# A change to a kernel

A Trainium2 kernel in raw Bass. Each change is traced through the code before it is run; then its result is given, and at the end why.

## The inputs

From the reference program:

~~~python
kernel_name = 'mk_decoder_preln_d2_seqx_r4_3b2358'
~~~

The reference program's inputs, by name, type and shape:

~~~text
x: float32 [16, 112, 512]
ctx_2048: float32 [16, 375, 512]
mask_BxSx4224_bf0: bool [16, 112, 1056]
L0_attn_weight_qkv: float32 [768, 512]
L0_attn_weight_proj: float32 [512, 512]
L0_xattn_ln_w: float32 [512]
L0_xattn_ln_b: float32 [512]
L0_xattn_wq: float32 [2048, 512]
L0_xattn_wq_scale: float32 []
L0_xattn_q_in_scale: float32 [512]
L0_xattn_wqx: float32 [2048, 512]
L0_xattn_wqx_scale: float32 []
L0_xattn_qx_in_scale: float32 [512]
L0_xattn_wk: float32 [1024, 512]
L0_xattn_wk_scale: float32 []
L0_xattn_k_in_scale: float32 [512]
L0_xattn_wv: float32 [1024, 512]
L0_xattn_wv_scale: float32 []
L0_xattn_v_in_scale: float32 [512]
L0_xattn_w_kv_x: float32 [2048, 512]
L0_xattn_qln_w: float32 [128]
L0_xattn_qln_b: float32 [128]
L0_xattn_kln_w: float32 [128]
L0_xattn_kln_b: float32 [128]
L0_xattn_qxln_w: float32 [128]
L0_xattn_qxln_b: float32 [128]
L0_xattn_kxln_w: float32 [128]
L0_xattn_kxln_b: float32 [128]
L0_xattn_wproj: float32 [512, 4096]
L0_xattn_proj_w_scale: float32 []
L0_xattn_proj_in_scale: float32 []
L0_xattn_proj_smooth: float32 [4096]
L0_ffn_gate_w: float32 [512, 8]
L0_ffn_w1: float32 [8, 512, 448]
L0_ffn_w2: float32 [8, 448, 512]
L0_ffn_w3: float32 [8, 512, 448]
L0_ffn_sw1: float32 [512, 448]
L0_ffn_sw2: float32 [448, 512]
L0_ffn_sw3: float32 [512, 448]
L0_ffn_expert_bias: float32 [8]
L1_attn_Wq: float32 [512, 512]
L1_attn_bq: float32 [512]
L1_attn_Wk: float32 [512, 512]
L1_attn_bk: float32 [512]
L1_attn_Wv: float32 [512, 512]
L1_attn_bv: float32 [512]
L1_attn_Wo: float32 [512, 512]
L1_attn_bo: float32 [512]
L1_xattn_wq: float32 [512, 512]
L1_xattn_wk: float32 [512, 512]
L1_xattn_wv: float32 [512, 512]
L1_xattn_wo: float32 [512, 512]
L1_ffn_W_up: float32 [2048, 512]
L1_ffn_W_gate: float32 [2048, 512]
L1_ffn_W_down: float32 [512, 2048]
~~~

## The kernel

This version passes the check below. Parts that the changes do not touch are left out, as marked.

~~~python
from contextlib import ExitStack
import concourse.bass as bass
from concourse import mybir
from concourse.alu_op_type import AluOpType as ALU
F32 = mybir.dt.float32
F32R = mybir.dt.float32r
BF16 = mybir.dt.bfloat16
U16 = mybir.dt.uint16
I32 = mybir.dt.int32
ACT = mybir.ActivationFunctionType
AX = mybir.AxisListType
P = 128
B = 16
S = 112
D = 512
DC = D // P
# ... lines 17 to 19 left out
def wait(eng, sem, value):
    if isinstance(value, int) and value <= 0:
        return
    eng.wait_ge(sem, value)
# ... lines 24 to 58 left out
    def sb(self, ctx, name, shape, dt):
        return ctx.enter_context(self.nc.sbuf_tensor(name, shape, dt))
# ... lines 61 to 90 left out
def grouped_attention(k, x, following, raw, zT, mask, yrow, ahead):
    nc, ps = k.nc, k.ps
    T, GROUP = S, 4
    wq, wk, wv, wo = following.parts()
    bias_cols, bias_o = following.bias_cols, following.bias_o
    scale = 32.0 ** -0.5
# ... lines 97 to 102 left out
    with ExitStack() as ctx:
        def sb(n, shape, dt=F32):
            return k.sb(ctx, f"a1_{n}", shape, dt)
# ... lines 106 to 134 left out
        def _(pe):
# ... lines 136 to 141 left out
            def project_unit(n):
                g, part, m = n // 8, (wq, wk)[n % 8 // 4], n % 4
# ... lines 144 to 188 left out
            def project_out(t):
                pe.wait_ge(s["out_low"], t + 2)
                pe.wait_ge(s["unit_taken"], min(2 * t + 11, 32))
                wait(pe, s["x_done"], t)
                for c in range(DC):
                    mm = product(pe, ps[6][0:T, :], [h[:, c, :] for h in oT], [h[:, c, :] for h in wo],
                                 c == 0, c == DC - 1)
                mm.then_inc(s["y_in_psum"], 1)
# ... lines 197 to 231 left out
        def _(act):
# ... lines 233 to 238 left out
            def take_unit(n):
# ... lines 240 to 242 left out
                act.activation(out[:, g % 2, m, :], ps[unit_bank(n)][:, 0:GROUP * T], ACT.Identity, scale=by,
                               bias=bias_cols[:, col:col + 1]).then_inc(s["unit_taken"], 1)
# ... lines 245 to 247 left out
            def exponential(t, r):
                act.wait_ge(s["minus_max"], 4 * t + r + 1)
                for c in range(4):
                    op = act.activation(prob[:, t % 2, r, c, :], prob[:, t % 2, r, c, :], ACT.Exp,
                                        bias=neg_max[:, r, c:c + 1], accum_out=total[:, r, c:c + 1])
# ... lines 253 to 256 left out
            def out_high(t):
                act.wait_ge(s["outT_in_psum"], t + 1)
                act.activation(oT[0][:], tiled(7), ACT.Copy).then_inc(s["out_high"], 1)
# ... lines 260 to 300 left out
        def _(dve):
            def normalise(b):
                wait(dve, s["zT_in_psum"], b - 1)
                if b >= READY:
                    dve.wait_ge(s["first_rooted"], 1 if b < 8 else 2 if b < LATE else 3)
                dve.tensor_scalar(z[:, b % 2], x[:, b, :], k.mean_var[0:T, b, 0:1], k.rstd[0:T, b:b + 1],
                                  ALU.subtract, ALU.mult).then_inc(s["z_ready"], 1)
# ... lines 308 to 328 left out
            def z_low(b):
                dve.wait_ge(s["z_high"], b + 1)
                high = zT[0][:, b // GROUP % 2, :, of_batch(b)]
                dve.tensor_tensor(zT[1][:, b // GROUP % 2, :, of_batch(b)], tiled(z_bank(b)), high.bitcast(F32),
                                  ALU.subtract).then_inc(s["z_low"], 1)
            def tops(t):
                dve.wait_ge(s["scores_in_psum"], t + 1)
                wait(dve, s["probsT_in_psum"], 4 * (t - 1))
                for r in range(4):
                    dve.tensor_tensor(prob[:, t % 2, r], tiled(r)[0:T], mask[:, None, :].to_broadcast([T, 4, T]),
                                      ALU.add).then_inc(s["scores_masked"], 1)
                    dve.wait_ge(s["scores_masked"], 4 * t + r + 1)
                    dve.tensor_reduce(neg_max[:, r], prob[:, t % 2, r], AX.X, ALU.max, negate=True)\
                        .then_inc(s["minus_max"], 1)
# ... lines 343 to 349 left out
            def add_out(t):
                dve.wait_ge(s["y_in_psum"], t + 2)
                dve.wait_ge(s["x_biased"], t + 1)
                dve.tensor_tensor(x[:, t, :], ps[6][0:T, :], x[:, t, :], ALU.add).then_inc(s["x_done"], 1)
# ... lines 354 to 402 left out
        def _(pool):
            def divide(t):
                for r in range(4):
                    pool.wait_ge(s["inverse_ready"], 2 * t + r // 2 + 1)
                    pool.tensor_tensor(prob[:, t % 2, r], prob[:, t % 2, r],
                                       inverse[:, r, :, None].to_broadcast([T, 4, T]), ALU.mult).then_inc(s["probs_ready"], 1)
# ... lines 409 to 445 left out
LN_W, LN_B = 22, 26
# ... lines 447 to 450 left out
HALF_HEADS = 8
FP8_MAX = 448.0
NT = S * B // P
# ... lines 454 to 467 left out
class HalfWeights:
    def __init__(self, k, raw, high, low, raw_scale, proj_scale):
        self.k, self.raw, self.high, self.low = k, raw, high, low
        self.raw_scale, self.proj_scale = raw_scale, proj_scale
# ... lines 472 to 475 left out
        self.scaled = [piece for piece in self.by_pool if self.scale_of(*piece) is not None]
    def on_dve(self, half, i):
        return i in QS or half < 2 or (half == 2 and i not in OS)
    def scale_of(self, half, i):
        if i in OS:
            return self.proj_scale[:]
# ... lines 482 to 484 left out
        return self.raw_scale[:, kind, i % DC:i % DC + 1]
# ... lines 486 to 488 left out
    def scale_raw(self, act, half, which):
        for i in which:
            raw = piece_of(*self.raw, i)
            act.wait_ge(self.k.weight_landed[i], 16 * (half + 1))
            act.activation(raw, raw, ACT.Copy, scale=self.scale_of(half, i)).then_inc(self.k.piece_scaled, 1)
    def round_high(self, act, half, which):
        for i in which:
            raw, out, scale = piece_of(*self.raw, i), piece_of(*self.high, i), self.scale_of(half, i)
            act.wait_ge(self.k.weight_landed[i], 16 * (half + 1))
            if (half, i) in self.scaled:
                act.wait_ge(self.k.piece_scaled, self.scaled.index((half, i)) + 1)
                scale = None
            act.activation(out, raw, ACT.Copy, scale=1.0 if scale is None else scale).then_inc(self.k.piece_high, 1)
# ... lines 502 to 506 left out
    def low_by_dve(self, dve, half, which):
        for i in which:
            scale = self.scale_of(half, i)
            dve.wait_ge(self.k.piece_high, self.every.index((half, i)) + 1)
            dve.scalar_tensor_tensor(out=piece_of(*self.low, i), in0=piece_of(*self.raw, i),
                                     scalar=1.0 if scale is None else scale, in1=piece_of(*self.high, i).bitcast(F32),
                                     op0=ALU.mult, op1=ALU.subtract).then_inc(self.k.piece_low_dve, 1)
    def wait_low(self, eng, half, which):
        piece = (half, max(which))
        if self.on_dve(*piece):
            eng.wait_ge(self.k.piece_low_dve, self.by_dve.index(piece) + 1)
        else:
# ... lines 519 to 525 stand in the diff
    w, wo = weights.high
    w_low, wo_low = weights.low
    xq_raw, ctx_raw = arriving
    wq, wk, wv = ([w[:, :, a:b], w_low[:, :, a:b]] for a, b in ((0, 1024), (1024, 1536), (1536, 2048)))
    wo_parts = [w_ for w_ in (wo[:], wo_low[:])]
    STEPS = 2 * B
    KT, KN = (1, S) if own else (3, KEYS // 3)
    NK = KT * KN
    H, GR = HALF_HEADS, HALF_HEADS // 2
# ... lines 535 to 538 left out
    U = 2 + 2 * KT
# ... lines 540 to 546 left out
    NV = 3 if own else 1
    NQ = min(NV, 2)
    names = ("xq_ready", "xv_ready", "ctx_high", "ctx_low", "unit_in_psum", "stat", "centre", "vareps",
             "rooted", "normed", "v_ready", "turned_in_psum", "turned_ready", "scores_in_psum", "minus_max", "exp_done",
# ... lines 551 to 553 left out
    with ExitStack() as ctx:
        def sb(n, shape, dt=F32):
            return k.sb(ctx, f"{name}_{n}", shape, dt)
        xq = sb("xq", [P, NV, DC, S], F32R)
# ... lines 558 to 575 left out
        scaled = sb("scaled", [P, H, S])
        clipped = probT_rows[:, 0].rearrange("p j a t -> p (j a t)").bitcast(BF16).rearrange("p (h t) -> p h t", t=S) \
            if own else sb("clipped", [P, H, S], BF16)[:]
        magic = sb("magic", [P, H, S], BF16)
# ... lines 580 to 614 left out
        def _(sp):
# ... lines 616 to 630 left out
            if own:
                weights.load(sp, pieces[0], OS)
                sp.wait_ge(k.x_stored, 16 * NT)
                sp.dma_start(x[:], x1.rearrange("b s d -> s b d")).then_inc(s["x_landed"], 16)
# ... lines 635 to 660 left out
        def _(pool):
            def root(b, n):
                rows = unit_rows(n)
                pool.wait_ge(s["centre"], 4 * (LU * b + n + 1))
                pool.tensor_tensor(ve[0:rows, n, :], mv[0:rows, n, :, 1], k.eps[0:rows, 0:4], ALU.add)\
                    .then_inc(s["vareps"], 1)
                pool.wait_ge(s["vareps"], LU * b + n + 1)
                pool.tensor_tensor(rstd[0:rows, n, :], ve[0:rows, n, :], k.half[0:rows, 0:4], ALU.pow)\
                    .then_inc(s["rooted"], 1)
# ... lines 670 to 674 left out
            def step(g, one_more, base=0):
                at = g % B if isinstance(g, int) else None
# ... lines 677 to 690 left out
        def _(pe):
# ... lines 692 to 725 left out
            def turn(b):
# ... lines 727 to 734 left out
                for n, groups in enumerate(KG):
                    for i, g in enumerate(groups):
                        for j in range(KT):
                            at = (i * KT + j) * KN
                            mm = pe.transpose(ps[TBANK[2 + n]][:, at:at + KN], kn[:, j, g, :], k.ident[0:KN, 0:KN])
                    mm.then_inc(s["turned_in_psum"], 1)
            def project_out(b):
                pe.wait_ge(s["cat_rounded"], b + 1)
                for h in range(H):
                    if isinstance(b, int) and b % B == 0 and h % 2 == 0:
                        weights.wait_low(pe, half_of(b), OS[h // 2:h // 2 + 1])
                    mm = product(pe, ps[Y_BANK][0:S, :], [catq[:, h, :]], [part[:, h, :] for part in wo_parts],
                                 h == 0, h == H - 1)
                mm.then_inc(s["y_in_psum"], 1)
# ... lines 749 to 758 left out
            def turn_probs(b, t):
# ... lines 760 to 765 left out
                for i in range(HS):
                    for j in range(KT):
                        at = (i * KT + j) * S
# ... lines 769 to 771 left out
            def weigh_values(b, pair):
# ... lines 773 to 779 left out
                at = (pair % 2) * 2 * S
# ... lines 781 to 830 left out
        def _(act):
# ... lines 832 to 856 left out
            def take_turned(b):
                for n in range(TG):
                    act.wait_ge(s["turned_in_psum"], TG * b + n + 1)
                    if n < 2:
                        out = qT[:, 4 * n:4 * n + 4, :].rearrange("p h t -> p (h t)")
                        at = ln_q
                    else:
                        out = kT[:, KG[n - 2][0]:KG[n - 2][-1] + 1, :].rearrange("p g t -> p (g t)")
                        at = ln_k
                    act.activation(out, ps[TBANK[n]][:, 0:out.shape[1]], ACT.Identity, scale=head_ln[:, at:at + 1],
                                   bias=head_ln[:, at + 1:at + 2]).then_inc(s["turned_ready"], 1)
            def exponential(b, t):
# ... lines 869 to 871 left out
                for i in range(HS):
                    h = HS * t + i
                    op = act.activation(prob[:, t % SLOTS, i, :], score_bank(t)[0:S, i * NK:(i + 1) * NK], ACT.Exp,
                                        bias=neg_max[:, h:h + 1], accum_out=total[:, h:h + 1])
# ... lines 876 to 885 left out
            def step(b, one_more, base=0):
                at = b % B if isinstance(b, int) else None
# ... lines 888 to 934 left out
        def _(dve):
# ... lines 936 to 939 left out
            def measure(b, n):
                rows = unit_rows(n)
                dve.wait_ge(s["unit_in_psum"], U * b + n + 1)
                for h in range(4):
                    dve.bn_stats(stats[0:rows, n, h, :], unit_bank(n)[0:rows, h * P:(h + 1) * P]).then_inc(s["stat"], 1)
# ... lines 945 to 950 left out
            def normalise(b, n):
                rows = unit_rows(n)
                if n == 0:
                    wait(dve, s["turned_in_psum"], TG * b)
                dve.wait_ge(s["rooted"], LU * b + n + 1)
                for h in range(4):
                    out = qn[:, 4 * n + h, :] if n < 2 else kn[:, n - 2, h, :]
                    op = dve.tensor_scalar(out, unit_bank(n)[0:rows, h * P:(h + 1) * P], mv[0:rows, n, h, 0:1],
                                           rstd[0:rows, n, h:h + 1], ALU.subtract, ALU.mult)
                op.then_inc(s["normed"], 1)
# ... lines 961 to 994 left out
            def add_out(b, base=0):
                dve.wait_ge(s["y_in_psum"], b + 1)
                if own and isinstance(b, int) and b == 0:
                    dve.wait_ge(s["x_landed"], 16)
                rows = x[:, bass.ds(sequence(b, base), 1), :].rearrange("p b d -> p (b d)")
                dve.tensor_tensor(rows, ps[Y_BANK][0:S, :], rows, ALU.add).then_inc(s["x_done"], 1)
            def step(b, one_more, base=0):
                first = isinstance(b, int) and b == 0
                at = b % B if isinstance(b, int) else None
# ... lines 1004 to 1093 left out
UP_COLS = DC * HID
# ... lines 1095 to 1108 left out
CHUNKS = {chunk(part, j): (part, j) for j in range(SETS) for part in "UGD"}
# ... lines 1110 to 1127 left out
class SecondWeights:
# ... lines 1129 to 1135 left out
    def parts(self):
        numbers = {c: n for n, c in FOLLOWING.items()}
        return [(self.high_of(numbers[c]), self.low_of(numbers[c])) for c in "qkvo"]
def expert_layer(k, x, io, wt, raw, yrow, following):
    nc, ps = k.nc, k.ps
    E = EXPERTS
# ... lines 1142 to 1164 left out
    def spent(eng, n):
        if n < 0:
            return
        part, j = CHUNKS[n]
# ... lines 1169 to 1171 left out
        def sb(n, shape, dt=F32):
            return k.sb(ctx, f"moe_{n}", shape, dt)
# ... lines 1174 to 1183 left out
        bias = sb("bias", [S, E])
# ... lines 1185 to 1195 left out
        before = sb("before", [S, S])
# ... lines 1197 to 1493 left out
            def measure(g):
                for b in range(4 * g, 4 * g + 4):
                    dve.bn_stats(stats[:, b, :], x[:, b, :]).then_inc(s["stat"], 1)
                for b in range(4 * g, 4 * g + 4):
                    dve.wait_ge(s["stat"], b + 1)
                    dve.bn_aggr(k.mean_var[0:S, b, :], stats[:, b, :]).then_inc(s["centre"], 1)
                dve.wait_ge(s["centre"], 4 * g + 4)
                dve.tensor_scalar(ve[:, 4 * g:4 * g + 4], k.mean_var[0:S, 4 * g:4 * g + 4, 1], EPS, None, ALU.add)\
                    .then_inc(s["vareps"], 1)
            def normalise(b):
                dve.wait_ge(s["rooted"], b // 4 + 1)
                if b >= 8:
                    dve.wait_ge(s["rzT_in_psum"], b - 7)
                    dve.wait_ge(z_stored[b % 8], 16)
                dve.tensor_scalar(side[:, b % 8, :], x[:, b, :], k.mean_var[0:S, b, 0:1], k.rstd[0:S, b:b + 1],
                                  ALU.subtract, ALU.mult).then_inc(s["z_ready"], 1)
            def z_low(b):
                dve.wait_ge(s["z_high"], b + 1)
                dve.tensor_tensor(by_group(b // 4, 1)[:, :, b % 4, :],
                                  ps[b % 4][:, 0:DC * S].rearrange("p (c t) -> p c t", t=S),
                                  by_group(b // 4, 0)[:, :, b % 4, :].bitcast(F32), ALU.subtract).then_inc(s["z_low"], 1)
# ... lines 1515 to 1539 left out
            def scale_rows(n):
                c, b = n % 2, n // 2
                if n < 8:
                    dve.wait_ge(z_stored[n % 8], 32)
                else:
                    dve.wait_ge(scattered[n % 8], 16 * (n // 8))
                dve.tensor_scalar(side[:, n % 8, :], x[:, b, :], k.mean_var[0:S, b, 0:1], scaled_by[:, c, b:b + 1],
                                  ALU.subtract, ALU.mult).then_inc(s["scaled"], 1)
# ... lines 1548 to 1680 left out
def wide_attention_layer(k, x, io, stream, magnitudes):
# ... lines 1682 to 1691 left out
    with ExitStack() as ctx:
        def sb(n, shape, dt=F32):
            return k.sb(ctx, f"wide_{n}", shape, dt)
        weights = [[sb(f"w{n}{i}", [P, DC, D], F32R) for i in range(2)] for n in "qkvo"]
        wq, wk, wv, wo = weights
# ... lines 1697 to 1724 left out
        def _(sp):
# ... lines 1726 to 1736 left out
            for m in range(MLP_SLOTS):
                at = (1 + m) * MLP_COLS
# ... lines 1739 to 1756 left out
        def _(pe):
# ... lines 1758 to 1778 left out
            def project_out(b):
                wait(pe, s["x_done"], b)
                pe.wait_ge(s["out_low"], b + 1)
                for c in range(DC):
                    mm = product(pe, ps[7][0:S, :], [h[:, c, :] for h in oT], [h[:, c, :] for h in wo],
                                 c == 0, c == DC - 1)
                mm.then_inc(s["y_in_psum"], 1)
# ... lines 1786 to 1849 left out
        def _(act):
# ... lines 1851 to 1864 left out
                act.activation(qT[0][:], tiled(4), ACT.Copy).then_inc(s["q_ready"], 1)
# ... lines 1866 to 1879 left out
            def out_high(b):
                act.wait_ge(s["outT_in_psum"], b + 1)
                act.activation(oT[0][:], tiled(6), ACT.Copy).then_inc(s["out_high"], 1)
# ... lines 1883 to 1925 left out
        def _(dve):
# ... lines 1927 to 1931 left out
            def normalise(b):
                wait(dve, s["zT_in_psum"], b)
                dve.tensor_scalar(z[:], x[:, b, :], k.mean_var[0:S, b, 0:1], k.rstd[0:S, bass.ts(b, 1)],
                                  ALU.subtract, ALU.mult).then_inc(s["z_ready"], 1)
            def z_low(b):
                dve.wait_ge(s["z_high"], b + 1)
                dve.tensor_tensor(zT[1][:], tiled(6), zT[0][:].bitcast(F32), ALU.subtract).then_inc(s["z_low"], 1)
# ... lines 1939 to 1963 left out
            def add_out(b):
                dve.wait_ge(s["y_in_psum"], b + 1)
                dve.tensor_tensor(x[:, b, :], ps[7][0:S, :], x[:, b, :], ALU.add).then_inc(s["x_done"], 1)
# ... lines 1967 to 2020 left out
MLP_COLS = 3 * D
MLP_SLOTS = 4
def ternary_mlp_layer(k, x, io, stream, magnitudes):
    nc, ps = k.nc, k.ps
    GB = 4
    G = B // GB
# ... lines 2027 to 2031 left out
    with ExitStack() as ctx:
# ... lines 2033 to 2050 left out
        def raw(m, n):
            at = (1 + m % MLP_SLOTS) * MLP_COLS + n * D
# ... lines 2053 to 2122 left out
        def _(dve):
            def normalise(g, j):
                b = GB * g + j
                wait(dve, s["zT_in_psum"], GB * (g - 1) + j + 1)
                dve.tensor_scalar(z[:, j, :], x[:, b, :], k.mean_var[0:S, b, 0:1], k.rstd[0:S, bass.ts(b, 1)],
                                  ALU.subtract, ALU.mult).then_inc(s["z_ready"], 1)
            def z_low(g):
                for j in range(GB):
                    dve.wait_ge(s["z_high"], GB * g + j + 1)
                    dve.tensor_tensor(zT[1][:, :, j, :], ps[j][:, 0:DC * S].rearrange("p (c t) -> p c t", t=S),
                                      zT[0][:, :, j, :].bitcast(F32), ALU.subtract).then_inc(s["z_low"], 1)
# ... lines 2134 to 2143 left out
            def step(g, one_more):
# ... lines 2145 to 2149 left out
                for m in range(MC):
# ... lines 2151 to 2155 left out
                    if one_more and MC - 6 <= m < MC - 6 + GB:
                        normalise(g + 1, m - MC + 6)
                    dve.wait_ge(s["gate_in_psum"], n + 1)
                    dve.wait_ge(s["silu_ready"], n + 1)
                    dve.scalar_tensor_tensor(out=h[:, m % 2, :], in0=ps[2 + m % 2][:, 0:N], scalar=neg_scale[:, 1:2],
                                             in1=silu[:, m % 2, :], op0=ALU.mult, op1=ALU.mult).then_inc(s["h_ready"], 1)
                low(MC - 1)
                if one_more:
                    z_low(g + 1)
                dve.wait_ge(s["y_in_psum"], MC * g + MC)
                for j in range(GB):
                    dve.scalar_tensor_tensor(out=x[:, GB * g + j, :], in0=ps[4 + j][0:S, :], scalar=neg_scale[0:S, 2:3],
                                             in1=x[:, GB * g + j, :], op0=ALU.mult, op1=ALU.add).then_inc(s["x_done"], 1)
            dve.tensor_reduce(one[:], magnitudes[:], AX.X, ALU.add).then_inc(s["sum_ready"], 1)
            for j in range(GB):
                normalise(0, j)
            dve.wait_ge(s["total_in_psum"], 1)
            dve.tensor_scalar(mean[:], ps[7][:, 0:3], 1.0 / (D * HIDDEN), 1e-8, ALU.mult, ALU.add)\
                .then_inc(s["mean_ready"], 1)
            dve.wait_ge(s["mean_ready"], 1)
            dve.tensor_scalar(neg_scale[:], mean[:], -1.0, None, ALU.mult).then_inc(s["scale_ready"], 1)
            dve.tensor_scalar(half[:, 0, :], mean[:], 0.5, None, ALU.mult).then_inc(s["scale_ready"], 1)
            dve.tensor_scalar(half[:, 1, :], mean[:], -0.5, None, ALU.mult).then_inc(s["scale_ready"], 1)
            dve.wait_ge(s["scale_ready"], 3)
            sign(0)
            z_low(0)
# ... lines 2182 to 2184 left out
        def _(sp):
            for m in range(MLP_SLOTS, MC):
                sp.wait_ge(s["sign"], 3 * (m - MLP_SLOTS) + 3)
                at = (1 + m % MLP_SLOTS) * MLP_COLS
                sp.dma_start(stream[:, at:at + MLP_COLS], io["L1f"][m]).then_inc(landed[m % MLP_SLOTS], 16)
# ... lines 2190 to 2193 left out
    k.next_stage()
NEAR = 2 * B
# ... lines 2196 to 2202 stand in the diff
    row_landed = [k.sem(f"open_row_landed{i}") for i in range(len(ROW_PARTS))]
    pieces = [(io["L0_qkv"], w, a) for a in range(0, 3072, 1024)] + [(io["L0_proj"], wo, a) for a in (0, 1024)]
# ... lines 2205 to 2207 left out
    with ExitStack() as ctx:
# ... lines 2209 to 2213 left out
        def _(sp):
            rows = io["x_by_position"].rearrange("(t p) d -> p t d", p=P)
            for i, (a, b) in enumerate(ROW_PARTS):
                sp.dma_start(xt[:, a:b, :], rows[:, a:b, :]).then_inc(row_landed[i], 16)
            for i, (src, dst, a) in enumerate(pieces):
                sp.dma_start(raw[:, i, :], src[:, a:a + 1024]).then_inc(landed[i], 16)
            sp.dma_start(cols[:], io["L0x_columns"]).then_inc(s["cols_landed"], 16)
        @block.gpsimd
        def _(pool):
            pool.memset(mask[:], 0.0).then_inc(s["made"], 1)
            pool.memset(zeros[:], 0.0).then_inc(s["made"], 1)
            pool.memset(ident16[:], 0.0).then_inc(s["made"], 1)
            pool.wait_ge(s["made"], 3)
            pool.affine_select(out=ident16[:], in_=ident16[:], compare_op=ALU.not_equal, fill=1.0, base=0,
# ... lines 2228 to 2244 left out
        def _(dve):
            dve.wait_ge(s["masked"], 3)
            for j in range(4):
                near = slice(NEAR * j, NEAR * j + NEAR)
                dve.tensor_copy(mask4[near].rearrange("p (c t) -> p c t", t=NEAR),
                                mask[near, None, near].to_broadcast([NEAR, 4, NEAR]))
            for i, (a, b) in enumerate(ROW_PARTS):
                dve.wait_ge(row_landed[i], 16)
                for t in range(a, b):
                    dve.bn_stats(stats[:, t, :], xt[:, t, :]).then_inc(s["stat"], 1)
# ... lines 2255 to 2264 left out
            dve.reciprocal(in_inverse[:], cols[:, IN_SCALE:IN_SCALE + 16]).then_inc(s["products"], 1)
            dve.tensor_tensor(raw_scale[:], cols[:, IN_SCALE:IN_SCALE + 16].rearrange("p (v c) -> p v c", c=DC),
                              cols[:, W_SCALE:W_SCALE + 4, None].to_broadcast([P, 4, DC]), ALU.mult)\
                .then_inc(s["products"], 1)
            dve.reciprocal(smooth_inverse[:], cols[:, SMOOTH:SMOOTH + 32]).then_inc(s["products"], 1)
# ... lines 2270 to 2291 stand in the diff
            return k.sb(ctx, f"a0_{n}", shape, dt)
        z, q, zT, prob, probT = in_place
# ... lines 2294 to 2300 left out
        stats = sb("stats", [T, 6])
        mv = sb("mv", [T, NT, 2])
# ... lines 2303 to 2309 stand in the diff
        shifted = sb("shifted", [P, 4, DC * T])
        near_scores = k.banks[:, 0:4, 0:4 * NEAR]
# ... lines 2312 to 2314 left out
        def part(w, c, cols):
            return [h[:, c, cols] for h in w]
# ... lines 2317 to 2323 left out
        def _(sp):
            def store_inputs(t):
                sp.wait_ge(s["rounded"], 4 * t + 4)
                sp.dma_start(io["xq_dram"][:, :, t, :], xq_cross[:, t % 2]).then_inc(k.xq_stored[t % 2], 16)
            sp.dma_start(k.zs_dram.rearrange("(t p) d -> p t d", p=P),
                         zeros[:, None, :].to_broadcast([P, SPARSE, D])).then_inc(s["cleared"], 16)
            for which in (QS, KS, VS):
                weights.load(sp, weight_pieces(io, 0), which)
            for t in range(NT):
                sp.wait_ge(s["x_done"], t + 1)
                sp.dma_start(x1[:, 8 * t:8 * t + 8, :].rearrange("b s d -> s b d"), xt[:, t, :]).then_inc(k.x_stored, 16)
                if t >= 2:
                    store_inputs(t - 2)
            store_inputs(NT - 2)
            store_inputs(NT - 1)
# ... lines 2339 to 2359 stand in the diff
                pe.wait_ge(s["z_ready"], t + 1)
                wait(pe, s["kv_taken"], t)
# ... lines 2362 to 2364 left out
            def project_qkv(t):
                pe.wait_ge(s["z_low"], t + 1)
                wait(pe, s["k_ready"], t)
                for bank, cols, sem in ((4, slice(0, D), "q_in_psum"), (5, slice(D, D + 2 * P), "kv_in_psum")):
                    for c in range(DC):
                        mm = product(pe, ps[bank][:, 0:cols.stop - cols.start], part(zT, c, slice(0, T)),
                                     part(wqkv, c, cols), c == 0, c == DC - 1)
# ... lines 2372 to 2378 stand in the diff
            def transpose_k(t):
                pe.wait_ge(s["kv_taken"], t + 1)
                pe.transpose(ps[4][:, 0:T], kv[:, t % 3, 0:P], k.ident[:]).then_inc(s["kT_in_psum"], 1)
            def scores(t):
                pe.wait_ge(s["q_ready"], t + 1)
                pe.wait_ge(s["k_ready"], t + 1)
                wait(pe, s["out_low"], t - 1)
                for r in range(4):
                    pe.matmul(ps[r][:, 0:4 * NEAR], ident16[:], mask4[:], start=True, stop=False)
# ... lines 2388 to 2392 left out
            def project_out(t):
                pe.wait_ge(s["out_low"], t + 1)
                wait(pe, s["x_done"], t)
                for c in range(DC):
                    mm = product(pe, ps[7], part(oT, c, slice(0, T)), part(wo, c, slice(0, D)), c == 0, c == DC - 1)
                mm.then_inc(s["y_in_psum"], 1)
            def weigh_values(t):
# ... lines 2400 to 2404 left out
                        mm = pe.matmul(ps[j][strip(r), 0:4 * NEAR], kv[strip(j), t % 3, P + 32 * r:P + 32 * r + 32],
                                       probT[strip(j), t % 2, r].rearrange("p c t -> p (c t)"), start=True, stop=True)
# ... lines 2407 to 2414 stand in the diff
            transpose_z(0)
            project_qkv(0)
            transpose_q(0)
# ... lines 2418 to 2436 stand in the diff
        def _(act):
            def z_high(t):
                act.wait_ge(s["zT_in_psum"], t + 1)
                act.activation(zT[0][:], tiled(5), ACT.Copy).then_inc(s["z_high"], 1)
            def take_q(t):
                act.wait_ge(s["q_in_psum"], t + 1)
                act.activation(q[:], ps[4], ACT.Copy, scale=32.0 ** -0.5).then_inc(s["q_taken"], 1)
# ... lines 2444 to 2447 left out
            def take_qT(t):
                act.wait_ge(s["qT_in_psum"], t + 1)
                act.activation(qT[:], tiled(6), ACT.Copy).then_inc(s["q_ready"], 1)
# ... lines 2451 to 2459 stand in the diff
                op.then_inc(s["exp_done"], 1)
# ... lines 2461 to 2474 stand in the diff
            take_qT(0)
# ... lines 2476 to 2497 stand in the diff
                wait(dve, s["zT_in_psum"], t)
                dve.tensor_scalar(z[:], xt[:, t, :], k.mean_var[:, t, 0:1], k.rstd[:, t:t + 1],
                                  ALU.subtract, ALU.mult).then_inc(s["z_ready"], 1)
# ... lines 2501 to 2514 stand in the diff
                    .then_inc(s["divided"], 1)
# ... lines 2516 to 2519 left out
            def out_low(t):
                dve.wait_ge(s["out_high"], t + 1)
                dve.tensor_tensor(in_strips(oT[1]), heads_of_strips(), in_strips(oT[0]).bitcast(F32), ALU.subtract)\
                    .then_inc(s["out_low"], 1)
            def add_out(t):
                dve.wait_ge(s["y_in_psum"], t + 1)
                dve.tensor_tensor(xt[:, t, :], ps[7], xt[:, t, :], ALU.add).then_inc(s["x_done"], 1)
            def measure(t):
                dve.wait_ge(s["x_done"], t + 1)
                dve.bn_stats(stats[:], xt[:, t, :]).then_inc(s["stat"], 1)
                dve.wait_ge(s["stat"], t + 1)
                dve.bn_aggr(mv[:, t, :], stats[:]).then_inc(s["centre"], 1)
                dve.wait_ge(s["centre"], t + 1)
                dve.tensor_scalar(ve[:, t:t + 1], mv[:, t, 1:2], 1.0 + EPS, EPS * EPS, ALU.mult, ALU.add)\
                    .then_inc(s["vareps"], 1)
            def normalise_twice(t):
                dve.wait_ge(s["rooted"], t + 1)
                if t == 0:
                    dve.wait_ge(s["cleared"], 16)
                wait(dve, s["z2T_in_psum"], t)
                dve.tensor_scalar(z2[:], xt[:, t, :], mv[:, t, 0:1], rstd[:, t:t + 1], ALU.subtract, ALU.mult)\
                    .then_inc(s["z2_ready"], 1)
# ... lines 2542 to 2548 stand in the diff
                dve.tensor_scalar(flat(magic[:]).bitcast(U16), yt.bitcast(U16), 0x7F80, 0x7F80,
                                  ALU.bitwise_and, ALU.bitwise_and).then_inc(s["exponent"], 1)
                dve.wait_ge(s["exponent"], t + 1)
                dve.tensor_scalar(flat(magic[:]), flat(magic[:]), 2.0 ** -6, 1.5 * 2.0 ** 20, ALU.max, ALU.mult)\
# ... lines 2553 to 2561 stand in the diff
                        wait(dve, k.xq_stored[t % 2], 16 * (t // 2))
                        out = xq_cross[:, t % 2].rearrange("p b (c s) -> p c b s", s=8)
                    dve.tensor_tensor(out,
                                      shifted[:, v].rearrange("p (c b s) -> p c b s", b=B, s=8),
                                      magic[:, v].rearrange("p (c b s) -> p c b s", b=B, s=8),
                                      ALU.subtract).then_inc(s["rounded"], 1)
# ... lines 2568 to 2595 stand in the diff
    return raw, k.sb(ctx, f"{name}_low", shape, F32R)
def decoder(nc, io):
    with ExitStack() as top:
        k = Core(nc, top)
        constants(k)
        x1 = nc.dram_tensor("x_after_L0_attention", (B, S, D), F32, kind="Internal").ap()
        xq_dram = nc.dram_tensor("L0_quantised_inputs", (P, B, NT, DC * 8), BF16, kind="Internal").ap()
        io["xq_dram"] = xq_dram
        k.zs_dram = nc.dram_tensor("expert_rows", (SPARSE * SLOT, D), F32, kind="Internal").ap()
# ... lines 2605 to 2612 stand in the diff
                a0_qkv = [k.sb(place, f"a0_qkv{i}", [P, DC, 768], F32R) for i in range(2)]
                z, q = (k.sb(place, f"a0_{n}", [P, D], F32) for n in ("z", "q"))
# ... lines 2615 to 2618 left out
            w = k.sb(cross, "w", [P, DC, 2048], F32R)
            wo = k.sb(cross, "wo", [P, HALF_HEADS, D], F32R)
            wo_raw, wo_low = raw_and_low(k, cross, "wo", [P, HALF_HEADS, D])
            weights = HalfWeights(k, (w_raw, wo_raw), (w, wo), (w_low, wo_low), products_of[0], products_of[4])
            with ExitStack() as place:
                cross_inputs = (k.sb(place, "cross_xq_raw", [P, DC * S], BF16), k.sb(place, "cross_ctx_raw", [P, DC, KEYS], F32))
            with ExitStack() as ctx:
                xq = k.sb(ctx, "xq_self", [P, 3, B, DC, S], BF16)
                with ExitStack() as first:
                    mask4 = k.sb(first, "a0_mask4", [P, 4 * NEAR], BF16)
                    ident16 = k.sb(first, "a0_ident16", [P, P], BF16)
                    zeros = k.sb(first, "a0_zeros", [P, D], F32)
                    with ExitStack() as stage:
                        mask = k.sb(stage, "a0_mask", [P, P], F32)
# ... lines 2633 to 2639 stand in the diff
                k.sb(ctx, "cross_xq_place", [P, DC * S], BF16)
                k.sb(ctx, "cross_ctx_place", [P, DC, KEYS], F32)
                normed_attention(k, "cross", x, x1, xq_dram, io, "cross", weights, cross_inputs, products_of)
# ... lines 2643 to 2711 left out
    io = {n: nc.dram_tensor(f"in_{n}", v.shape, _mybir.dt.from_np(v.dtype), kind="ExternalInput").ap()
          for n, v in lay.items()}
# ... lines 2714 to 2718 left out
~~~

## The check

Each version is built for the chip and then run in the instruction-level simulator with its race detector on. The run must end, and the outputs must be finite and agree with the reference within bounds. A version can fail by a data race, a semaphore race, a deadlock, NaN or inf, wrong values, a read of memory that it has not written, or a refusal by the build. The simulator fills memory that was never written with NaN and refuses most reads of bytes that still belong to an earlier tile.

## Change 1, to the kernel above

~~~diff
--- before.py
+++ after.py
@@ -519,7 +519,7 @@
             eng.wait_ge(self.k.piece_low_pool, self.by_pool.index(piece) + 1)
 def normed_attention(k, name, x, x1, inputs, io, phase, weights, arriving, products_of):
     nc, ps = k.nc, k.ps
-    raw_scale, in_inverse, ln_cols, smooth_inverse, proj_scale, head_ln = products_of
+    raw_scale, in_inverse, in_affine, smooth_inverse, proj_scale, head_ln = products_of
     own = phase == "self"
     ln_q, ln_k = (0, 2) if own else (4, 6)
     base_half = 0 if own else 2
@@ -2196,7 +2196,7 @@
 ROW_PARTS = [(0, 4), (4, 8), (8, 12), (12, 14)]
 def open_first_layer(k, io, place, xt, w, wo, mask, mask4, ident16, zeros, cols, products_of):
     nc = k.nc
-    raw_scale, in_inverse, ln_cols, smooth_inverse, proj_scale, head_ln = products_of
+    raw_scale, in_inverse, in_affine, smooth_inverse, proj_scale, head_ln = products_of
     names = ("cols_landed", "weight_high", "weight_low", "stat", "centre", "vareps", "rooted", "made", "masked",
              "products", "squared")
     s = {n: k.sem(f"open_{n}") for n in names}
@@ -2270,22 +2270,25 @@
             dve.tensor_tensor(proj_scale[:], cols[:, PROJ_SCALE:PROJ_SCALE + 1],
                               cols[:, PROJ_SCALE + 1:PROJ_SCALE + 2], ALU.mult).then_inc(s["products"], 1)
             dve.tensor_copy(head_ln[:], cols[:, HEAD_LN:HEAD_LN + 8]).then_inc(s["products"], 1)
-            dve.tensor_copy(ln_cols[:], cols[:, LN_W:LN_W + 2 * DC]).then_inc(s["products"], 1)
-            dve.wait_ge(s["products"], 6)
+            dve.wait_ge(s["products"], 1)
+            for part, at in zip(in_affine, (LN_W, LN_W + DC)):
+                dve.tensor_tensor(part[:], in_inverse[:].rearrange("p (v c) -> p v c", c=DC),
+                                  cols[:, None, at:at + DC].to_broadcast([P, 4, DC]), ALU.mult).then_inc(s["products"], 1)
+            dve.wait_ge(s["products"], 7)
             for n in (0, 4):
                 dve.tensor_scalar(head_ln[:, n:n + 2], head_ln[:, n:n + 2], P ** -0.5, None, ALU.mult)\
                     .then_inc(s["squared"], 1)
             dve.wait_ge(s["squared"], 2)
             dve.wait_ge(s["weight_low"], len(pieces))
     k.next_stage()
-def first_layer(k, io, weights, in_place, xt, x1, xq, wqkv, wo, mask4, ident16, in_inverse, ln_cols, zeros):
+def first_layer(k, io, weights, in_place, xt, x1, xq, wqkv, wo, mask4, ident16, in_affine, zeros):
     nc, ps = k.nc, k.ps
     T = P
     names = ("z_ready", "zT_in_psum", "z_high", "z_low", "q_in_psum", "kv_in_psum", "q_taken", "kv_taken",
              "qT_in_psum", "kT_in_psum", "q_ready", "k_ready", "scores_in_psum", "minus_max", "exp_done",
              "scores_turned", "inverse_ready", "divided", "probsT_ready", "outT_in_psum", "out_high",
              "out_low", "y_in_psum", "x_done", "cleared", "stat", "centre", "vareps", "rooted",
-             "z2_ready", "z2T_in_psum", "z2T_taken", "scaled", "clipped", "exponent", "magic", "shifted", "rounded")
+             "z2_ready", "z2T_in_psum", "scaled", "clipped", "exponent", "magic", "shifted", "rounded")
     s = {n: k.sem(f"a0_{n}") for n in names}
     with ExitStack() as ctx:
         def sb(n, shape, dt=F32):
@@ -2303,7 +2306,6 @@
         ve = sb("ve", [T, NT])
         rstd = sb("rstd", [T, NT])
         z2 = zeros
-        z2T = sb("z2T", [P, DC, T])
         y = sb("y", [P, 2, 4, DC * T], BF16)
         xq_cross = sb("xq_cross", [P, 2, B, DC * 8], BF16)
         magic = sb("magic", [P, 4, DC * T], BF16)
@@ -2339,21 +2341,11 @@
             sp.wait_ge(s["cleared"], 16)
         @block.gpsimd
         def _(pool):
-            def scale_rows(t):
-                pool.wait_ge(s["z2T_taken"], t + 1)
-                wait(pool, s["shifted"], t - 1)
-                pool.tensor_tensor(y[:, t % 2].rearrange("p v (c t) -> p v c t", c=DC),
-                                   z2T[:, None, :, :].to_broadcast([P, 4, DC, T]),
-                                   in_inverse[:].rearrange("p (v c) -> p v c", c=DC)[:, :, :, None]
-                                   .to_broadcast([P, 4, DC, T]), ALU.mult).then_inc(s["scaled"], 1)
             def root(t):
                 pool.wait_ge(s["vareps"], t + 1)
                 pool.tensor_tensor(rstd[:, t:t + 1], ve[:, t:t + 1], k.half[:, 0:1], ALU.pow).then_inc(s["rooted"], 1)
-            root(0)
-            for t in range(1, NT):
+            for t in range(NT):
                 root(t)
-                scale_rows(t - 1)
-            scale_rows(NT - 1)
         @block.tensor
         def _(pe):
             def transpose_z(t):
@@ -2372,7 +2364,7 @@
                     mm.then_inc(s[sem], 1)
             def transpose_q(t):
                 pe.wait_ge(s["q_taken"], t + 1)
-                wait(pe, s["z2T_taken"], t - 4)
+                wait(pe, s["scaled"], 4 * (t - 3))
                 for c in range(DC):
                     mm = pe.transpose(tiled(6)[:, c, :], q[:, c * P:(c + 1) * P], k.ident[:])
                 mm.then_inc(s["qT_in_psum"], 1)
@@ -2407,8 +2399,8 @@
                 mm.then_inc(s["outT_in_psum"], 1)
             def transpose_z2(t):
                 pe.wait_ge(s["z2_ready"], t + 1)
-                pe.wait_ge(s["q_ready"], min(t + 5, NT))
-                wait(pe, s["z2T_taken"], t)
+                pe.wait_ge(s["q_ready"], min(t + 4, NT))
+                wait(pe, s["scaled"], 4 * t)
                 for c in range(DC):
                     mm = pe.transpose(tiled(6)[:, c, :], z2[:, c * P:(c + 1) * P], k.ident[:])
                 mm.then_inc(s["z2T_in_psum"], 1)
@@ -2418,19 +2410,19 @@
             transpose_k(0)
             transpose_z(1)
             for t in range(NT + 3):
+                if t >= 3:
+                    transpose_z2(t - 3)
                 if t < NT:
                     scores(t)
-                if t + 1 < NT:
-                    project_qkv(t + 1)
-                if 2 <= t < NT + 2:
-                    project_out(t - 2)
                 if 1 <= t < NT + 1:
                     weigh_values(t - 1)
                 if t + 1 < NT:
+                    project_qkv(t + 1)
+                if 1 <= t < NT + 1:
+                    project_out(t - 1)
+                if t + 1 < NT:
                     transpose_q(t + 1)
                     transpose_k(t + 1)
-                if t >= 3:
-                    transpose_z2(t - 3)
                 if t + 2 < NT:
                     transpose_z(t + 2)
         @block.scalar
@@ -2451,9 +2443,9 @@
             def take_kT(t):
                 act.wait_ge(s["kT_in_psum"], t + 1)
                 act.activation(kT[:], ps[4][:, 0:T], ACT.Copy).then_inc(s["k_ready"], 1)
-            def exponentials(t):
+            def exponentials(t, strips):
                 act.wait_ge(s["minus_max"], t + 1)
-                for r in range(4):
+                for r in strips:
                     for c in range(4):
                         op = act.activation(prob[:, r, c, :], prob[:, r, c, :], ACT.Exp,
                                             bias=neg_max[:, r, c:c + 1], accum_out=total[:, r, c:c + 1])
@@ -2461,14 +2453,14 @@
             def out_high(t):
                 act.wait_ge(s["outT_in_psum"], t + 1)
                 act.activation(in_strips(oT[0]), heads_of_strips(), ACT.Copy).then_inc(s["out_high"], 1)
-            def take_z2T(t):
+            def scale_inputs(t, v):
                 act.wait_ge(s["z2T_in_psum"], t + 1)
-                wait(act, s["scaled"], t)
+                wait(act, s["shifted"], t - 1)
                 for c in range(DC):
-                    op = act.activation(z2T[:, c, :].rearrange("p (b i) -> p b i", b=B),
+                    op = act.activation(y[:, t % 2, v, c * T:(c + 1) * T].rearrange("p (b i) -> p b i", b=B),
                                         tiled(6)[:, c, :].rearrange("p (i b) -> p b i", b=B), ACT.Identity,
-                                        scale=ln_cols[:, c:c + 1], bias=ln_cols[:, DC + c:DC + c + 1])
-                op.then_inc(s["z2T_taken"], 1)
+                                        scale=in_affine[0][:, v, c:c + 1], bias=in_affine[1][:, v, c:c + 1])
+                op.then_inc(s["scaled"], 1)
             z_high(0)
             take_q(0)
             take_kv(0)
@@ -2476,22 +2468,29 @@
             take_kT(0)
             z_high(1)
             for t in range(NT + 3):
+                if t >= 3:
+                    scale_inputs(t - 3, 1)
+                    scale_inputs(t - 3, 2)
+                if 1 <= t < NT + 1:
+                    out_high(t - 1)
+                if t >= 3:
+                    scale_inputs(t - 3, 3)
                 if t < NT:
-                    exponentials(t)
+                    exponentials(t, (0, 1))
                 if t + 1 < NT:
                     take_q(t + 1)
                     take_kv(t + 1)
-                if 1 <= t < NT + 1:
-                    out_high(t - 1)
+                if t < NT:
+                    exponentials(t, (2, 3))
                 if t + 1 < NT:
                     take_qT(t + 1)
                     take_kT(t + 1)
-                if t >= 3:
-                    take_z2T(t - 3)
                 if t + 2 < NT:
                     z_high(t + 2)
                 if t >= NT:
                     weights.round_high(act, 0, (QS, KS, VS)[t - NT])
+                if 2 <= t < NT + 2:
+                    scale_inputs(t - 2, 0)
         @block.vector
         def _(dve):
             def normalise(t):
@@ -2501,14 +2500,15 @@
             def z_low(t):
                 dve.wait_ge(s["z_high"], t + 1)
                 dve.tensor_tensor(zT[1][:], tiled(5), zT[0][:].bitcast(F32), ALU.subtract).then_inc(s["z_low"], 1)
-            def tops(t):
+            def turn_scores(t):
                 dve.wait_ge(s["scores_in_psum"], t + 1)
                 wait(dve, s["probsT_ready"], t)
                 dve.transpose(prob[:].rearrange("p r c t -> p r (c t)"), near_scores).then_inc(s["scores_turned"], 1)
+            def tops(t):
                 dve.wait_ge(s["scores_turned"], t + 1)
                 dve.tensor_reduce(neg_max[:], prob[:], AX.X, ALU.max, negate=True).then_inc(s["minus_max"], 1)
             def turn_probs(t):
-                dve.wait_ge(s["exp_done"], t + 1)
+                dve.wait_ge(s["exp_done"], 2 * t + 2)
                 dve.reciprocal(inverse[:], total[:]).then_inc(s["inverse_ready"], 1)
                 dve.wait_ge(s["inverse_ready"], t + 1)
                 dve.tensor_tensor(prob[:], prob[:], inverse[:, :, :, None].to_broadcast([T, 4, 4, NEAR]), ALU.mult)\
@@ -2542,7 +2542,7 @@
             def flat(a):
                 return a.rearrange("p v n -> p (v n)")
             def shift(t):
-                dve.wait_ge(s["scaled"], t + 1)
+                dve.wait_ge(s["scaled"], 4 * t + 4)
                 yt = flat(y[:, t % 2])
                 dve.tensor_scalar(yt, yt, FP8_MAX, -FP8_MAX, ALU.min, ALU.max).then_inc(s["clipped"], 1)
                 dve.wait_ge(s["clipped"], t + 1)
@@ -2553,9 +2553,9 @@
                     .then_inc(s["magic"], 1)
                 dve.wait_ge(s["magic"], t + 1)
                 dve.tensor_tensor(flat(shifted[:]), yt, flat(magic[:]), ALU.add).then_inc(s["shifted"], 1)
-            def round_back(t):
+            def round_back(t, parts):
                 dve.wait_ge(s["shifted"], t + 1)
-                for v in range(4):
+                for v in parts:
                     if v < 3:
                         out = xq[:, v].rearrange("p b c s -> p c b s")[:, :, :, 8 * t:8 * t + 8]
                     else:
@@ -2568,28 +2568,32 @@
             normalise(0)
             z_low(0)
             normalise(1)
-            z_low(1)
+            turn_scores(0)
             for t in range(NT + 4):
+                if t + 1 < NT:
+                    z_low(t + 1)
+                if 2 <= t < NT + 2:
+                    measure(t - 2)
+                if t + 2 < NT:
+                    normalise(t + 2)
                 if t < NT:
                     tops(t)
                 if t >= 4:
-                    shift(t - 4)
-                if 3 <= t < NT + 3:
-                    normalise_twice(t - 3)
-                if t + 2 < NT:
-                    normalise(t + 2)
-                if t < NT:
-                    turn_probs(t)
-                if 2 <= t < NT + 2:
-                    add_out(t - 2)
+                    round_back(t - 4, (2, 3))
                 if 1 <= t < NT + 1:
                     out_low(t - 1)
                 if 2 <= t < NT + 2:
-                    measure(t - 2)
-                if t >= 4:
-                    round_back(t - 4)
-                if t + 2 < NT:
-                    z_low(t + 2)
+                    normalise_twice(t - 2)
+                if 3 <= t < NT + 3:
+                    shift(t - 3)
+                if 1 <= t < NT + 1:
+                    add_out(t - 1)
+                if t < NT:
+                    turn_probs(t)
+                if 3 <= t < NT + 3:
+                    round_back(t - 3, (0, 1))
+                if t + 1 < NT:
+                    turn_scores(t + 1)
 def raw_and_low(k, ctx, name, shape):
     with ExitStack() as place:
         raw = k.sb(place, f"{name}_raw", shape, F32)
@@ -2605,8 +2609,9 @@
         rows = k.sb(top, "x", [P, B, D], F32)
         with ExitStack() as cross:
             products_of = [k.sb(cross, n, shape, F32) for n, shape in (
-                ("raw_scale", [P, 4, DC]), ("in_inverse", [P, 16]), ("ln_cols", [P, 8]), ("smooth_inverse", [P, 32]),
+                ("raw_scale", [P, 4, DC]), ("in_inverse", [P, 16]), ("smooth_inverse", [P, 32]),
                 ("proj_scale", [P, 1]), ("head_ln", [P, 8]))]
+            products_of.insert(2, [k.sb(cross, n, [P, 4, DC], F32) for n in ("in_factor", "in_offset")])
             x = rows[0:S]
             w_raw, w_low = raw_and_low(k, cross, "w", [P, DC, 2048])
             with ExitStack() as place:
@@ -2633,7 +2638,7 @@
                         cols = k.sb(stage, "cols", [P, COLUMNS], F32)
                         open_first_layer(k, io, w_raw, rows[:, 0:NT, :], a0_qkv, a0_o, mask, mask4, ident16, zeros, cols, products_of)
                     first_layer(k, io, weights, (z, q, zT, prob, probT), rows[:, 0:NT, :], x1, xq, a0_qkv, a0_o,
-                                mask4, ident16, products_of[1], products_of[2], zeros)
+                                mask4, ident16, products_of[2], zeros)
                 k.next_stage()
                 normed_attention(k, "self", x, x1, xq, io, "self", weights, cross_inputs, products_of)
             with ExitStack() as ctx:
~~~

### Trace

1. The diff, hunk by hunk.
 - `normed_attention` and `open_first_layer` unpack `in_affine` instead of `ln_cols`.
 - The opening stage drops the `ln_cols` copy. It builds two [P,4,DC] products, with waits `products` 1 then 7.
 - `first_layer` loses the semaphore `z2T_taken` and the buffer `z2T`. Pool loses `scale_rows`.
 - PE: `transpose_q` and `transpose_z2` wait on `scaled` (bank 6). The loop is reordered, and `project_out` runs one trip earlier.
 - ACT: `exponentials` splits into two halves. `scale_inputs(t, v)` writes `y` from bank 6, with four `scaled` increments per tile.
 - DVE: `tops` splits into `turn_scores` and `tops`, `round_back` takes parts, and the loop is reordered.
 - `decoder`: `ln_cols` [P,8] goes, and `in_factor` and `in_offset` are inserted at index 2.

2. Are the products right? The `products` increments come from `in_inverse`, `raw_scale`, `smooth_inverse`, `proj_scale`, `head_ln`, then the two new ones: 7, matching the wait. The old total of 6 matched with the copy. The Trainium skill's PSUM page gives the VectorE queue as strict FIFO, so value 1 means the `in_inverse` reciprocal. `LN_W + DC` = 22 + 4 = 26 = `LN_B`. (z·w + b)·inv equals z·(w·inv) + b·inv, which is `scale=in_affine[0]`, `bias=in_affine[1]`. Only rounding differs before bf16.

3. Do indices still match? The list has five entries and the insert at 2 gives raw_scale 0, in_inverse 1, in_affine 2, smooth_inverse 3, proj_scale 4, head_ln 5. `products_of[0]` and `[4]` for `HalfWeights` are right, and `first_layer` takes `[2]`. No printed use of `ln_cols` survives; the left-out bodies cannot be read.

4. Space: the long-lived scope gains 2·64 − 32 = 96 bytes per partition, and the first layer loses 2048 for `z2T`. A total cannot be formed, and the growth is small.

5. New operands: the ACT input is bank 6 in PSUM, the output bf16 in SBUF, scale and bias fp32 [P,1] columns. ScalarE may read PSUM and takes per-partition pointers. `(b i)` has 16·8 = 128 = T.

6. Does `scaled` count tiles in order? ACT trip t ends with v=0 of tile t−2; trip t+1 does v=1,2,3 of that tile, then v=0 of the next. So 4u+4 means tile u is complete. Tile 0: 1 at trip 2, 4 at trip 3. Tile 13: v=0 at trip 15, the rest at trip 16 = NT+2. Both guards fit, and `shift` waits 4t+4.

7. Bank 6 in turn. PE trip 3: `transpose_z2(0)` waits `q_ready` 4, so `take_qT(3)` has read the bank; then `transpose_q(4)` waits `scaled` 4·(4−3) = 4, all four reads of tile 0. Trip 8: `transpose_z2(5)` waits `q_ready` 9 and `scaled` 20; `transpose_q(9)` waits 24. Trip 16: `min(17,14)` = 14. Trip 0's `transpose_q(1)` has no `scaled` wait, but `scores(0)` already waited `q_ready` 1. Every overwrite is covered.

8. Slots of `y`: `scale_inputs(u, v)` overwrites slot u%2, last used by `shift(u-2)`. Its wait `shifted` ≥ u−1 is that shift's final add. `round_back` reads `shifted` and `magic`, not `y`.

9. Can `shift(t-3)` clobber `shifted` or `magic` under the split `round_back`? On DVE trip t, `round_back(t-4, (2, 3))` comes before `shift(t-3)`, after `(0, 1)` of tile t−4 on trip t−1. Inside `shift`, the waits on `clipped` before `magic` is written and on `magic` before `shifted` is written count DVE instructions later than `round_back`, so the old reads are complete. `rounded` stays four per tile in order, so `store_inputs` at 4t+4 holds. The v=3 part of tile u waits the store of tile u−2, whose parts were complete at DVE trip u+2, so no cycle.

10. Banks 0–3: `scores(t)` waits `out_low` ≥ t−1, so the outputs of `weigh_values(t-2)` are read. `weigh_values(t-1)` then overwrites scores(t) in the same columns. Is the score read awaited? Its waits are left out. The old order also had scores(t) before `weigh_values(t-1)` with no printed wait between them that covered the turn, so the order must come from left-out waits. `scores_turned` still counts one per tile, and tile t is now turned on DVE trip t−1, earlier than before. Nothing printed breaks this.

11. Deadlock trace, middle trip t.
 - DVE: `z_low(t+1)` needs `z_high(t+1)` from ACT trip t−1. `measure(t-2)` needs `add_out(t-2)`, trip t−1. `tops(t)` follows `turn_scores(t)`. `out_low(t-1)` needs `out_high(t-1)`, early in ACT trip t, which needs PE's `weigh_values(t-1)`, placed before `project_qkv`.
 - `normalise_twice(t-2)` needs Pool's root after this trip's `measure`, and `z2T_in_psum` t−2 from the start of PE trip t.
 - `shift(t-3)` needs ACT's v=3, before `exponentials`. `add_out(t-1)` needs `project_out(t-1)`, which needs `out_low` t, already issued.
 - `turn_probs(t)` needs `exp_done` 2t+2; between the halves ACT needs `project_qkv(t+1)`, which needs only `z_low` t+2 and `k_ready` t+1.
 - `turn_scores(t+1)` needs PE trip t+1: `z2_ready` t−1 (issued), `q_ready` t+2 (ACT trip t), `scaled` 4(t−2) (ACT trip t).
 - ACT's closing `scale_inputs(t-2, 0)` needs the start of PE trip t+1, whose needs come before it on ACT. No cycle.

12. First and last trips. Before the loop `turn_scores(0)` needs `scores(0)`, which needs only prelude work; `transpose_z(1)` needs `normalise(1)`, issued before it. `z_low(1)` opens trip 0 and frees `project_qkv(1)`. At trips 14–16 the guards give `transpose_z2` 11–13; DVE trip 17 does only the last `round_back` parts.

13. Other single buffers. `oT[0]`: `out_high(t-1)` waits `weigh_values(t-1)`, behind `project_out(t-2)` on PE, and matmuls complete in program order. `prob`: `turn_scores(t+1)` waits `probsT_ready` t+1. `neg_max` and `total`: `tops(t+1)` follows `turn_probs(t)`, which waited for both exponential halves. `z2`: waits `z2T_in_psum` t, and `cleared` at t = 0.

14. Waits removed with Pool's `scale_rows`: `z2T_taken` and `shifted`. Their roles fall to `scaled` on PE and `shifted` in `scale_inputs`. `root` keeps its `vareps` wait.

15. Weighing: the riskiest new access is bank 6, shared by q and z2 over two ACT trips, closed by `wait(pe, s["scaled"], 4 * (t - 3))` in `transpose_q`. The residual risk is in left-out lines and slight rounding flips. The forecast is that the version passes.

Verdict before the run: it passes the check (chance of passing: 84 in 100).

### Result

The version passed the check. It also gave the right result on a Trainium2 chip.

## Why change 1 passed

A near version read memory that it had not written, or went out of bounds:

~~~text
RuntimeError: Attempt to read data for sbuf tensor a0_total (id: 49) accessed memory that's partially uninitialized
~~~

From that version to this one:

~~~diff
--- before.py
+++ after.py
@@ -2509,5 +2509,5 @@
                 dve.tensor_reduce(neg_max[:], prob[:], AX.X, ALU.max, negate=True).then_inc(s["minus_max"], 1)
             def turn_probs(t):
-                dve.wait_ge(s["exp_done"], t + 1)
+                dve.wait_ge(s["exp_done"], 2 * t + 2)
                 dve.reciprocal(inverse[:], total[:]).then_inc(s["inverse_ready"], 1)
                 dve.wait_ge(s["inverse_ready"], t + 1)
~~~

The easiest place to break was the split of `exponentials`. Formerly one call covered four strips and its last activation did `op.then_inc(s["exp_done"], 1)`, so `turn_probs(t)` could wait for `t + 1`. Now ACT calls it twice per tile, with `(0, 1)` and `(2, 3)`. `exp_done` therefore reaches 2t+1 after the first half of tile t and 2t+2 after the second.

The line that keeps it right is `dve.wait_ge(s["exp_done"], 2 * t + 2)`, placed ahead of `dve.reciprocal(inverse[:], total[:])`, which reads all four strips.

The near version kept `t + 1`. For tile 0 that value, 1, is met when only strips 0 and 1 of `total` have been written by `accum_out`, while `take_q(1)`, `take_kv(1)` and the second half are still ahead on ACT. The message names `a0_total` as "partially uninitialized", which fits that read. For tile 1 the near version's wait of 2 would already be met by tile 0, so stale sums could be read too (not run).

The rule comes from the code: a wait must reach at least the increments issued up to the last producer. The error is the message's. The later halves also stay safe, since `turn_scores(t + 1)` and `tops(t + 1)` follow `turn_probs(t)` on DVE.

The trace in hindsight. The forecast was right. Step 11, which gives `exp_done` as 2t+2, and step 13, which says `turn_probs(t)` waited for both halves, close the risk that the near version shows. Neither counts the two increments per tile, or says that `total` would otherwise be half unwritten at tile 0. The closing step names bank 6 as riskiest; the `scaled` waits that step 7 gives for that bank recount correctly as 4, 20 and 24. Step 10 rested on left-out waits between the read of the scores and `weigh_values`. The pass on simulator and chip shows no conflict there, but not which line prevents it.

To carry over. When a producer call that increments a semaphore once per tile is split into several calls, recount the increments per tile and check that each consumer's wait reaches the last part that it reads, starting with tile 0, where the other parts are still unwritten.
